# A change to a kernel

A Trainium2 kernel in raw Bass. Each change is traced through the code before it is run; then its result is given, and at the end why.

## The inputs

From the reference program:

~~~python
kernel_name = 'mk_flamingo_gated_d2_seqx_r8_573f72'
~~~

The reference program's inputs, by name, type and shape:

~~~text
x: float32 [8, 128, 512]
ctx_4096: float32 [8, 128, 512]
mask_BxSxS2_bk0: bool [8, 128, 128]
g_xattn: float32 [2]
g_ffn: float32 [2]
L0_xattn_position_bias: float32 [32, 128, 128]
L0_xattn_ln_weight: float32 [512]
L0_xattn_w_q: float32 [4096, 512]
L0_xattn_w_k: float32 [4096, 512]
L0_xattn_w_v: float32 [4096, 512]
L0_xattn_w_out: float32 [512, 4096]
L0_ffn_qweight: int32 [64, 512]
L0_ffn_qzeros: int32 [4, 64]
L0_ffn_scales: float32 [4, 512]
L0_ffn_bias: float32 [512]
L1_xattn_Wq_w: float32 [512, 512]
L1_xattn_Wq_b: float32 [512]
L1_xattn_Wk_w: float32 [512, 512]
L1_xattn_Wk_b: float32 [512]
L1_xattn_fn_w: float32 [512]
L1_xattn_qn_w: float32 [512]
L1_xattn_kn_w: float32 [512]
L1_ffn_base_W: float32 [512, 512]
L1_ffn_base_b: float32 [512]
L1_ffn_router_W: float32 [15, 512]
L1_ffn_router_b: float32 [15]
L1_ffn_A: float32 [8, 16, 512]
L1_ffn_B: float32 [8, 512, 16]
L1_ffn_expert_map: int32 [15]
~~~

## The kernel

This version passes the check below. Parts that the changes do not touch are left out, as marked.

~~~python
from contextlib import ExitStack
import concourse.bass as bass
from concourse import mybir
import numpy as np
P = 128
B = 8
D = 512
KC = D // P
TOK = B * P
HEADS = 32
GH = 4
GROUPS = HEADS // GH
NEXP = 8
RANK = 16
ER = NEXP * RANK
ROUT = 2 * NEXP - 1
RAW = 256
LORA_SCALE = 2.0
EPS_LN = 1e-5
EPS_RMS0 = 1e-5
EPS_RMS1 = 1e-6
MASKED = -1e30
CHUNKS = ["k0", "q0", "v0", "v1", "v2", "v3", "k1", "q1", "o0", "o1", "o2", "o3", "k2", "q2", "k3", "q3"]
NCH = len(CHUNKS)
SPLITS_LOOP = CHUNKS
SPLITS_FIRST = ["k0", "v0", "v1", "v2", "v3", "q0"] + CHUNKS[6:]
SLOTS = 8
VALUES = [f"v{b}" for b in range(B)]
LATER = ([f"{t}{h}{s}" for h in range(1, GH) for t in "kq" for s in "ab"]
         + [f"o{b}" for b in range(B)] + [f"p{b}" for b in range(B)])
UNITS_FIRST = ["k0a", "k0b"] + VALUES + ["q0a", "q0b"] + LATER
UNITS_LOOP = ["k0a", "k0b", "q0a", "q0b"] + VALUES + LATER
NUNIT = len(UNITS_LOOP)
RING = 4
DVE_UNITS = [u for u in UNITS_LOOP if u[0] in "op"]
NACT = NUNIT - len(DVE_UNITS)
PASSES = ((0, 0), (0, 1), (1, 0))
def build(nc, a, out):
    fp32, fp32r, i32, u8 = mybir.dt.float32, mybir.dt.float32r, mybir.dt.int32, mybir.dt.uint8
    ALU, ACT, AX = mybir.AluOpType, mybir.ActivationFunctionType, mybir.AxisListType.X
    cursor = [-(-nc.sbuf_base // 64) * 64]
    def place(name, shape, dt):
        size = int(np.prod(shape[1:])) * (1 if dt == u8 else 4)
        t = nc.alloc_sbuf_tensor_at(name, shape, dt, offset=cursor[0])
        cursor[0] += -(-size // 64) * 64
        assert cursor[0] <= nc.sbuf_usable_end, (name, cursor[0])
        return t
    acc = place("acc", [P, B, D], fp32)
# ... lines 49 to 51 left out
    tg = place("tg", [P, 4], fp32)
# ... lines 53 to 67 left out
    qt = place("qt", [P, TOK], fp32)
# ... lines 69 to 95 left out
    HB = B // 2
# ... lines 97 to 104 left out
    R_FFN, R_BQ, R_BASE = range(3)
# ... lines 106 to 122 left out
    ptw = place("ptw", [P, B, ER], fp32)
# ... lines 124 to 147 left out
    wbm = stage[:, 2, :]
    ctx = ExitStack()
    with ctx:
        bank = [ctx.enter_context(nc.psum_tensor(f"bank{i}", [P, D], fp32)) for i in range(8)]
        def sem(name):
            return ctx.enter_context(nc.semaphore(name))
        s_ident = sem("ident_in")
        s_k0 = sem("first_key_in")
        s_const = sem("const_in")
        s_var = sem("rms_steps")
        s_cin = [sem(f"ctx_in{b}") for b in range(B)]
        s_xin = [sem(f"x_in{q}") for q in range(2)]
        s_min = sem("mask_in")
        s_bias = sem("bias_in")
        s_stage = [sem(f"stage_in{i}") for i in range(SLOTS // 2)]
        s_d = sem("dve_prep")
        s_a = sem("act_prep")
        s_g = sem("pool_prep")
        s_cT = sem("ctx_transposed")
        s_xT = sem("x_transposed")
        s_css = sem("ctx_squares")
        s_chi = sem("ctx_hi")
        s_clo = sem("ctx_lo")
        s_xhi = sem("x_hi")
        s_xlo = sem("x_lo")
        s_mneg = sem("maskneg_done")
        s_h = sem("layernorm_x")
        s_xr = sem("rmsnorm_x")
# ... lines 176 to 188 left out
        s_p = sem("probs_scaled")
# ... lines 190 to 194 left out
        s_out = sem("stored")
# ... lines 196 to 210 left out
        S = {n: sem(f"t_{n}") for n in names}
        WEIGHTS = ("key", "ffn", "qry", "base", "ra")
# ... lines 213 to 221 left out
        s_cs = sem("t_ctx_in")
        s_bm1 = sem("t_bm_in")
        s_prep = sem("t_tables")
        s_quant = sem("t_dequant_steps")
        HALVES = [range(0, HB), range(HB, B)]
        part = lambda q: slice(q * HB, q * HB + HB)
        slot = lambda u, n: (u % 2, 2 + u % 2, u % HB)[n]
        ra_bank = (2, 3, 6, 7, 6, 7, 6, 7)
        base_bank = (2, 3, 0, 1)
        LAST = GROUPS - 1
        last_proj = GROUPS * NUNIT + un[f"q{GH - 1}b"] + 1
        last_unit = (GROUPS + 1) * NUNIT
        x1_done = lambda u: (LAST + 1) * len(DVE_UNITS) + dx[f"p{u}"] + 1
        def wchunk(n, c):
            if n == "ra":
                raw = stage[:, 0:2, :].rearrange("p a (b n) -> p (a b) n", b=2)[:, c, :]
                return raw, wra[:, 0, c, :], wra[:, 1, c, :]
            slot = {"key": 0, "ffn": KC, "qry": 0, "base": KC}[n]
            w = {"key": wt_a, "ffn": wt_f, "qry": wt_q, "base": wt_b}[n]
            return stage[:, slot + c, :], w[:, 0, c, :], w[:, 1, c, :]
        with nc.Block() as block:
            @block.sync
            def _(sp):
                def load(pair, slot):
                    sp.dma_start(stage[:, 2 * slot:2 * slot + 2, :], a["w0"][pair, :, :, :]).then_inc(s_stage[slot], 16)
                sp.dma_start(ident[:, :], a["ident"]).then_inc(s_ident, 16)
                for b in range(0, B, 2):
                    sp.dma_start(craw[:, b, :], a["ctx"][:, b, :]).then_inc(s_cin[b], 16)
                for j in range(1, 3):
                    load(j, j)
                for q in range(2):
                    sp.dma_start(xraw[:, 4 * q:4 * q + 4, :], a["x"][:, 4 * q:4 * q + 4, :]).then_inc(s_xin[q], 16)
                sp.dma_start(stage[:, 1, :], a["w0"][0, :, 1, :]).then_inc(s_stage[0], 16)
                sp.dma_start(masku[:, :, :], a["mask"]).then_inc(s_min, 16)
                load(3, 3)
                sp.dma_start(bias[:, :, :], a["bias"][0, :, :, :]).then_inc(s_bias, 16)
                def refill(g, first):
                    for j in ((1, 2, 0) + tuple(range(3, NCH // 2)) if first else range(NCH // 2)):
                        sp.wait_ge(s_wlo, g * NCH + max(wx_of[first][c] for c in CHUNKS[2 * j:2 * j + 2]) + 1)
                        load(g * (NCH // 2) + (j + ahead), j % ahead)
                    sp.wait_ge(s_bm, g * GH + GH)
                    sp.dma_start(bias[:, :, :], a["bias"][g + 1, :, :, :]).then_inc(s_bias, 16)
                refill(0, True)
                sp.dma_start(qw[:, :], a["qw"]).then_inc(s_dq, 16)
                sp.dma_start(zq[:, :], a["zq"]).then_inc(s_dq, 16)
                sp.dma_start(scl[:, :], a["scl"]).then_inc(s_dq, 16)
                sp.dma_start(rb[:, :], a["rb"].partition_broadcast(P)).then_inc(s_small, 16)
                sp.dma_start(emap_i[:, :], a["emap"].partition_broadcast(P)).then_inc(s_small, 16)
                sp.dma_start(experts8[:, :], a["consts"][ROUT * ROUT:].partition_broadcast(P)).then_inc(s_small, 16)
                with nc.allow_non_contiguous_dma("a column of 512 weights"):
                    sp.dma_start(fncol[:, :], a["fnw"].rearrange("(c p) -> p c", p=P)).then_inc(s_small, 16)
                with sp.Fori(1, GROUPS - 1) as g:
                    refill(g, False)
                for j in range(NCH // 2 - ahead):
                    sp.wait_ge(s_wlo, LAST * NCH + 2 * j + 2)
                    load(LAST * (NCH // 2) + j + ahead, j % ahead)
                sp.wait_ge(s_wlo, LAST * NCH + ix["o3"] + 1)
                sp.dma_start(stage[:, 0:KC, :], a["w_key"]).then_inc(s_raw["key"], 16)
                sp.wait_ge(s_s, GROUPS * 2 * GH)
                sp.wait_ge(s_raw["ffn"], KC)
                sp.dma_start(rows[:, :, :], a["rows"].partition_broadcast(P)).then_inc(s_rows, 16)
                sp.dma_start(bkr[:, :], a["bk"].partition_broadcast(P)).then_inc(s_bk, 16)
                sp.dma_start(fnw[:, :], a["fnw"].partition_broadcast(P)).then_inc(s_fnw, 16)
                sp.wait_ge(s_tlo["key"], KC)
                sp.dma_start(stage[:, 0:KC, :], a["w_qry"]).then_inc(s_raw["qry"], 16)
                sp.wait_ge(s_pv, GROUPS * 2 * GH)
                sp.dma_start(cs[:, :, :], a["ctx"]).then_inc(s_cs, 16)
                sp.wait_ge(s_tlo["ffn"], KC)
                sp.dma_start(stage[:, KC:2 * KC, :], a["w_base"]).then_inc(s_raw["base"], 16)
                sp.wait_ge(s_tlo["qry"], KC)
                sp.dma_start(stage[:, 0:2, :].rearrange("p a (b n) -> p (a b) n", b=2), a["w_ra"]).then_inc(s_raw["ra"], 16)
                sp.dma_start(wbm, a["w_bm"]).then_inc(s_bm1, 16)
                for u in range(B):
                    sp.wait_ge(S["x4"], u + 1)
                    sp.dma_start(out[u, :, :], acc[:, u, :]).then_inc(s_out, 16)
                sp.wait_ge(s_out, 16 * B)
            @block.gpsimd
            def _(pool):
                pool.memset(mhalf[:, :], -0.5).then_inc(s_g, 1)
                pool.wait_ge(s_g, 1)
                def w_lo(g, c, first=False):
                    i = ix[c]
                    kind, h = c[0], int(c[1])
                    src = stage[:, i % SLOTS, :]
                    if kind in "qk":
                        w = wq if kind == "q" else wk
                        hi, lo = (w[:, s, :, :].rearrange("p c d -> p (c d)") for s in (0, 1))
                    else:
                        hi, lo = wvo[:, 0, h, :], wvo[:, 1, h, :]
                    pool.wait_ge(s_whi, g * NCH + wx_of[first][c] + 1)
                    pool.tensor_tensor(lo, src, hi.bitcast(fp32), ALU.subtract).then_inc(s_wlo, 1)
                def biasmask(g, h):
                    if h == 0:
                        pool.wait_ge(s_bias, g * 16 + 16)
                    pool.wait_ge(s_sadd, g * 2 * GH + max(2 * h, 1))
                    pool.tensor_tensor(bm[:, h % 2, :, :], maskneg[:, :, :],
                                       bias[:, h:h + 1, :].to_broadcast([P, B, P]), ALU.add).then_inc(s_bm, 1)
                def rest(g):
                    for c in ("k1", "q1", "o0", "o1", "o2", "o3"):
                        w_lo(g, c)
                    biasmask(g, 1)
                    w_lo(g, "k2")
                    w_lo(g, "q2")
                    biasmask(g, 2)
                    w_lo(g, "k3")
                    w_lo(g, "q3")
                    biasmask(g, 3)
                values = ("v0", "v1", "v2", "v3")
                for c in ("k0",) + values:
                    w_lo(0, c, True)
                pool.wait_ge(s_d, 2 * B + 1)
                pool.tensor_tensor(rstd[:, :], vsum[:, :], mhalf[:, :], ALU.pow).then_inc(s_g, 1)
                pool.wait_ge(s_d, 2 * B + 2)
                pool.tensor_tensor(rrms[:, :], msq[:, :], mhalf[:, :], ALU.pow).then_inc(s_g, 1)
                pool.wait_ge(s_css, B)
                pool.tensor_scalar(kms[:, :], kss[:, :], 1.0 / D, EPS_RMS1, ALU.mult, ALU.add).then_inc(s_g, 1)
                pool.wait_ge(s_g, 4)
                pool.tensor_tensor(krr[:, :], kms[:, :], mhalf[:, :], ALU.pow).then_inc(s_g, 1)
                pool.wait_ge(s_mneg, 1)
                pool.wait_ge(s_xr, B)
                w_lo(0, "q0", True)
                biasmask(0, 0)
                rest(0)
                def group(g):
                    w_lo(g, "k0")
                    w_lo(g, "q0")
                    biasmask(g, 0)
                    for c in values:
                        w_lo(g, c)
                    rest(g)
                with pool.Fori(1, LAST) as g:
                    group(g)
                group(LAST)
                def split_lo(n, c):
                    raw, hi, lo = wchunk(n, c)
                    pool.wait_ge(s_thi[n], c + 1)
                    pool.tensor_tensor(lo, raw, hi.bitcast(fp32), ALU.subtract).then_inc(s_tlo[n], 1)
                def norm(u, n):
                    one = slice(u, u + 1)
                    pool.wait_ge(S[f"ag{n}"], u + 1)
                    pool.tensor_scalar(ve1[:, one], mv1[:, u, 1:2], EPS_LN, None, ALU.add).then_inc(S[f"ve{n}"], 1)
                    pool.wait_ge(S[f"ve{n}"], u + 1)
                    pool.tensor_tensor(rs1[:, one], ve1[:, one], mhalf[:, 0:1], ALU.pow).then_inc(S[f"rs{n}"], 1)
                    pool.wait_ge(S[f"rs{n}"], u + 1)
                    pool.tensor_scalar(nmr[:, one], mv1[:, u, 0:1], rs1[:, one], -1.0, ALU.mult, ALU.mult).then_inc(S[f"nr{n}"], 1)
                def key_root(u):
                    one = slice(u, u + 1)
                    pool.wait_ge(S["k_ss"], u + 1)
                    pool.tensor_scalar(k2ms[:, one], k2ss[:, one], 1.0 / D, EPS_RMS1, ALU.mult, ALU.add).then_inc(S["k_ms"], 1)
                    pool.wait_ge(S["k_ms"], u + 1)
                    pool.tensor_tensor(k2rr[:, one], k2ms[:, one], mhalf[:, 0:1], ALU.pow).then_inc(S["k_rr"], 1)
                def query_root(u):
                    one = slice(u, u + 1)
                    pool.wait_ge(S["q_ss"], u + 1)
                    pool.tensor_scalar(qms[:, one], qss[:, one], D * EPS_RMS1, None, ALU.add).then_inc(S["q_ms"], 1)
                    pool.wait_ge(S["q_ms"], u + 1)
                    pool.tensor_tensor(qsc[:, one], qms[:, one], mhalf[:, 0:1], ALU.pow).then_inc(S["q_rr"], 1)
                def add_row(u, row, xn, done):
                    pool.wait_ge(S["rows"], 2)
                    pool.wait_ge(S[xn], u + 1)
                    pool.tensor_tensor(acc[:, u, :], acc[:, u, :], rows[:, row, :], ALU.add).then_inc(S[done], 1)
                def features(u):
                    pool.wait_ge(s_cs, 16)
                    pool.wait_ge(s_fnw, 16)
                    pool.tensor_tensor(cs[:, u, :], cs[:, u, :], fnw[:, :], ALU.mult).then_inc(S["cs"], 1)
                for c in range(KC):
                    split_lo("key", c)
                for c in range(KC):
                    split_lo("ffn", c)
                norm(0, 0)
                norm(1, 0)
                split_lo("qry", 0)
                split_lo("qry", 1)
                key_root(0)
                norm(2, 0)
# ... lines 397 to 433 left out
            def _(act):
# ... lines 435 to 438 left out
                def context_hi(b):
                    act.wait_ge(s_cT, b + 1)
                    act.activation(ct[:, 0, :, b * P:(b + 1) * P], bank[b][:, :].rearrange("p (c t) -> p c t", c=KC),
                                   ACT.Copy).then_inc(s_chi, 1)
                def context_squares(b):
                    if b >= 2:
                        act.wait_ge(s_css, b - 1)
                    act.activation(qt[:, half(b % 2)], craw[:, b, :], ACT.Square,
                                   accum_out=kss[:, b:b + 1]).then_inc(s_css, 1)
                def w_hi(g, c, first):
                    i, un = ix[c], un_of[first]
                    kind, h = c[0], int(c[1])
                    if first and c == "k0":
                        act.wait_ge(s_k0, 16)
                    else:
                        act.wait_ge(s_stage[i // 2 % ahead], g * 32 + 16 * (i // 2 // ahead) + 16)
                    if kind in "qk":
                        last = un[f"{kind}{h - 1}b"] + NUNIT if h else un_of[False][f"{kind}{GH - 1}b"]
                        hi = (wq if kind == "q" else wk)[:, 0, :, :].rearrange("p c d -> p (c d)")
                    else:
                        last = un[f"v{B - 1}"] + NUNIT if kind == "o" else un[f"{'p' if h == GH - 1 else 'o'}{B - 1}"]
                        hi = wvo[:, 0, h, :]
                    act.wait_ge(s_unit, g * NUNIT + last + 1)
                    act.activation(hi, stage[:, i % SLOTS, :], ACT.Copy).then_inc(s_whi, 1)
                def empty(g, u, first):
                    i = un_of[first][u]
                    act.wait_ge(s_unit, g * NUNIT + NUNIT + i + 1)
                    if u[0] == "v":
                        dst = vals[:, int(u[1]), :]
                    else:
                        dst = (qt if u[0] == "q" else kt)[:, half("ab".index(u[2]))]
                    act.activation(dst, bank[i % RING][:, :], ACT.Copy).then_inc(s_aev, 1)
                def exps(g, h, halves):
                    for s in halves:
                        act.wait_ge(s_nmax, g * 2 * GH + 2 * h + s + 1)
                        for b in range(4 * s, 4 * s + 4):
                            act.activation(prob[:, b, :], prob[:, b, :], ACT.Exp, bias=nmax[:, b:b + 1],
                                           accum_out=esum[:, b:b + 1]).then_inc(s_exp, 1)
                def ao_hi(g, h):
                    for s in range(2):
                        act.wait_ge(s_pv, g * 2 * GH + 2 * h + s + 1)
                        act.activation(ao[:, h, 0, half(s)], bank[6 + s][:, :], ACT.Copy).then_inc(s_aohi, 1)
                def x_hi(b):
                    act.wait_ge(s_xT, b + 1)
                    for c in range(KC):
                        act.activation(xt[:, 0, c, b * P:(b + 1) * P], bank[4 + b % 4][:, c * P:(c + 1) * P],
                                       ACT.Copy, scale=cols[:, 0, c:c + 1]).then_inc(s_xhi, 1)
# ... lines 486 to 505 left out
                def key_scaled(c):
                    raw, hi, lo = wchunk("key", c)
                    act.wait_ge(s_raw["key"], 16)
                    act.wait_ge(s_small, 64)
                    act.activation(raw, raw, ACT.Copy, scale=fncol[:, c:c + 1]).then_inc(s_scaled, 1)
# ... lines 511 to 523 left out
                def group(g, first, last=False):
                    if first:
                        begin()
                    else:
                        for c in ("k0", "q0", "v0", "v1", "v2", "v3"):
                            w_hi(g, c, first)
                        empty(g, "k0a", first)
                        empty(g, "k0b", first)
                        w_hi(g, "k1", first)
                    if first:
                        for b in range(B):
                            if b >= B - 2:
                                for x in range(4):
                                    x_hi(4 * (b - B + 2) + x)
                            empty(g, f"v{b}", first)
                        empty(g, "q0a", first)
                        empty(g, "q0b", first)
                        w_hi(g, "q1", first)
                        for j in range(GH):
                            w_hi(g, f"o{j}", first)
                        exps(g, 0, range(2))
                    else:
                        empty(g, "q0a", first)
                        empty(g, "q0b", first)
                        w_hi(g, "q1", first)
                        for b in range(B):
                            empty(g, f"v{b}", first)
                            if b in (2, 3):
                                exps(g, 0, [b - 2])
                        for j in range(GH):
                            w_hi(g, f"o{j}", first)
                    for h in range(1, GH):
                        empty(g, f"k{h}a", first)
                        empty(g, f"k{h}b", first)
                        if h < GH - 1:
                            w_hi(g, f"k{h + 1}", first)
                        empty(g, f"q{h}a", first)
                        if last and h == 2:
                            for c in range(KC):
                                key_scaled(c)
                        empty(g, f"q{h}b", first)
                        if h < GH - 1:
                            w_hi(g, f"q{h + 1}", first)
                        ao_hi(g, h - 1)
                        exps(g, h, range(2))
                    if last:
                        for c in range(KC):
                            act.wait_ge(s_scaled, c + 1)
                            split_hi("key", c)
                        for c in range(KC):
                            split_hi("ffn", c)
                    ao_hi(g, GH - 1)
# ... lines 576 to 594 left out
                def hi(u, n):
                    act.wait_ge(S[f"T{n}"], u + 1)
                    act.activation(tt[:, slot(u, n), 0, :, :], bank[4 + u % 2][:, :].rearrange("p (c t) -> p c t", c=KC),
                                   ACT.Copy).then_inc(S[f"hi{n}"], 1)
                def key_squares(u):
                    act.wait_ge(S["k_b"], u + 1)
                    if u:
                        act.wait_ge(S["k_ss"], u)
                    act.activation(junk[:, :], kraw[:, u % HB, :], ACT.Square, accum_out=k2ss[:, u:u + 1]).then_inc(S["k_ss"], 1)
                def key_normed(u):
                    act.wait_ge(S["k_rr"], u + 1)
                    act.activation(kraw[:, u % HB, :], kraw[:, u % HB, :], ACT.Copy, scale=k2rr[:, u:u + 1]).then_inc(S["k_n"], 1)
                def query_squares(u):
                    act.wait_ge(S["q_b"], u + 1)
                    act.wait_ge(S["k_ss"] if u == 0 else S["q_ss"], B if u == 0 else u)
                    act.activation(junk[:, :], qbr[:, u % 2, :], ACT.Square, accum_out=qss[:, u:u + 1]).then_inc(S["q_ss"], 1)
                def query_out(u):
                    act.wait_ge(S["q_T"], u + 1)
                    if u >= 2:
                        act.wait_ge(S["s_mm"], u - 1)
                    act.activation(qtr[:, u % 2, :, :], bank[6][:, :].rearrange("p (c t) -> p c t", c=KC),
                                   ACT.Copy).then_inc(S["q_out"], 1)
# ... lines 617 to 622 left out
                def probs_out(u):
                    act.wait_ge(S["p_T"], u + 1)
                    if u >= 2:
                        act.wait_ge(S["pv"], u - 1)
                    act.activation(ptw[:, u % 2, :], bank[7][:, 0:P], ACT.Copy, scale=krr[:, u:u + 1]).then_inc(S["p_out"], 1)
                def ra_out(u):
                    act.wait_ge(S["ra"], u + 1)
                    act.activation(raq[:, u, 0:ER + ROUT], bank[ra_bank[u]][:, 0:ER + ROUT], ACT.Copy).then_inc(S["ra_out"], 1)
                def router_exp(q):
                    act.wait_ge(S["router"], 9 * q + 3)
                    act.activation(rt[:, 1, part(q), :], rt[:, 0, part(q), :], ACT.Exp).then_inc(S["lg_exp"], 1)
                def weighted_out(q):
                    act.wait_ge(S["hw_T"], q + 1)
                    act.activation(ptw[:, part(q), :], bank[4 + q][:, :].rearrange("p (u e) -> p u e", u=HB),
                                   ACT.Copy).then_inc(S["hw_out"], 1)
# ... lines 638 to 709 left out
                hi(7, 2)
                ra_out(5)
                ra_out(6)
                weighted_out(0)
                ra_out(7)
                router_exp(1)
                weighted_out(1)
            @block.vector
            def _(dve):
                dve.sem_inc(s_dev, len(DVE_UNITS))
                dve.sem_inc(s_sadd, 2)
                dve.sem_inc(s_aolo, 2)
                for b in range(B):
                    dve.wait_ge(s_chi, b + 1)
                    dve.tensor_tensor(ct[:, 1, :, b * P:(b + 1) * P], bank[b][:, :].rearrange("p (c t) -> p c t", c=KC),
                                      ct[:, 0, :, b * P:(b + 1) * P].bitcast(fp32), ALU.subtract).then_inc(s_clo, 1)
                for b in range(B):
                    if b % 4 == 0:
                        dve.wait_ge(s_xin[b // 4], 16)
# ... lines 729 to 732 left out
                dve.wait_ge(s_d, 2 * B)
                dve.tensor_scalar(vsum[:, :], mv[:, :, 1], EPS_LN, None, ALU.add).then_inc(s_d, 1)
                dve.wait_ge(s_min, 16)
                dve.tensor_copy(maskf[:, :, :], masku[:, :, :]).then_inc(s_mf, 1)
                dve.wait_ge(s_g, 2)
                dve.tensor_tensor(msq[:, :], rstd[:, :], rstd[:, :], ALU.mult).then_inc(s_var, 1)
                dve.wait_ge(s_var, 1)
                dve.tensor_tensor(rscale[:, :], msq[:, :], mv[:, :, 1], ALU.mult).then_inc(s_var, 1)
                dve.wait_ge(s_var, 2)
                dve.tensor_scalar(msq[:, :], rscale[:, :], EPS_RMS0, None, ALU.add).then_inc(s_d, 1)
                dve.wait_ge(s_mf, 1)
                dve.tensor_scalar(maskneg[:, :, :], maskf[:, :, :], 1.0, -MASKED, ALU.subtract, ALU.mult).then_inc(s_mneg, 1)
                dve.wait_ge(s_g, 3)
                dve.tensor_tensor(rscale[:, :], rstd[:, :], rrms[:, :], ALU.mult).then_inc(s_var, 1)
                dve.wait_ge(s_css, B)
                dve.wait_ge(s_var, 3)
                for b in range(B):
                    dve.tensor_scalar(xnorm[:, b, :], xraw[:, b, :], mv[:, b, 0:1], rscale[:, b:b + 1],
                                      ALU.subtract, ALU.mult).then_inc(s_xr, 1)
                for b in range(B):
                    dve.wait_ge(s_xhi, b * KC + KC)
# ... lines 754 to 793 left out
                def pt_out(g, h):
                    for s in range(2):
                        dve.wait_ge(s_pt, g * 2 * GH + 2 * h + s + 1)
                        dve.tensor_copy(pt[:, 4 * s:4 * s + 4, :],
                                        bank[6 + s][:, :].rearrange("p (b k) -> p b k", b=4)).then_inc(s_pte, 1)
                def ao_lo(g, h):
                    for s in range(2):
                        dve.wait_ge(s_aohi, g * 2 * GH + 2 * h + s + 1)
                        dve.tensor_tensor(ao[:, h, 1, half(s)], bank[6 + s][:, :], ao[:, h, 0, half(s)].bitcast(fp32),
                                          ALU.subtract).then_inc(s_aolo, 1)
# ... lines 804 to 809 left out
                def group(g, last):
                    for h in range(GH):
                        softmax_in(g, h)
                        if h == 3:
                            add_out(g, "o0")
                            add_out(g, "o1")
                        softmax_out(g, h, 0)
                        if h == 3:
                            add_out(g, "o2")
                        softmax_out(g, h, 1)
                        if last and h == 0:
                            zeros()
                            router_tables()
                        if last and h in (1, 2):
                            dequant(2 * h - 2)
                        if h == 3:
                            add_out(g, "o3")
                        pt_out(g, h)
                        if last and h in (1, 2):
                            dequant(2 * h - 1)
                        if h == 3:
                            add_out(g, "o4")
                            add_out(g, "o5")
                        ao_lo(g, h)
# ... lines 834 to 872 left out
                def lo(u, n):
                    dve.wait_ge(S[f"hi{n}"], u + 1)
                    dve.tensor_tensor(tt[:, slot(u, n), 1, :, :], bank[4 + u % 2][:, :].rearrange("p (c t) -> p c t", c=KC),
                                      tt[:, slot(u, n), 0, :, :].bitcast(fp32), ALU.subtract).then_inc(S[f"lo{n}"], 1)
# ... lines 877 to 883 left out
                def key_out(u):
                    dve.wait_ge(S["k_T"], u + 1)
                    dve.tensor_tensor(kt1[:, u, :, :], bank[6 + u % 2][:, :].rearrange("p (c t) -> p c t", c=KC),
                                      qkcol[:, :].unsqueeze(2).to_broadcast([P, KC, P]), ALU.mult).then_inc(S["k_out"], 1)
                def gated(u, b, scalar, sig, done):
                    dve.wait_ge(S[sig], u + 1)
                    dve.scalar_tensor_tensor(out=acc[:, u, :], in0=bank[b][:, :], scalar=scalar, in1=acc[:, u, :],
                                             op0=ALU.mult, op1=ALU.add).then_inc(S[done], 1)
                def x2(u):
                    dve.wait_ge(S["rsf"], u + 1)
                    gated(u, u % 2, tg[:, 2:3], "y0", "x2")
                def query(u):
                    dve.wait_ge(S["q_mm"], u + 1)
                    if u >= 2:
                        dve.wait_ge(S["q_T"], u - 1)
                        dve.wait_ge(S["q_ss"], u - 1)
                    dve.tensor_tensor(qbr[:, u % 2, :], bank[2 + u % 2][:, :], rows[:, R_BQ, :], ALU.add).then_inc(S["q_b"], 1)
                def scores_max(u):
                    one = slice(u, u + 1)
# ... lines 903 to 906 left out
                    dve.scalar_tensor_tensor(out=nm1[:, one], in0=nm1[:, one], scalar=-1.0, in1=qsc[:, one],
                                             op0=ALU.mult, op1=ALU.mult).then_inc(S["s_neg"], 1)
                def scores_sum(u):
                    one = slice(u, u + 1)
                    dve.wait_ge(S["s_exp"], u + 1)
                    dve.reciprocal(rc1[:, one], es1[:, one]).then_inc(S["s_rc"], 1)
                    dve.wait_ge(S["s_rc"], u + 1)
                    dve.tensor_scalar(rg1[:, one], rc1[:, one], tg[:, 1:2], None, ALU.mult).then_inc(S["s_rg"], 1)
                def x3(u):
                    dve.wait_ge(S["s_rg"], u + 1)
                    gated(u, 1, rg1[:, u:u + 1], "pv", "x3")
                def x4(u):
                    dve.wait_ge(S["rsb"], u + 1)
                    gated(u, base_bank[u % HB], tg[:, 3:4], "o_mm2", "x4")
                def logits(q):
                    us = part(q)
                    bc = [P, HB, ROUT]
                    dve.wait_ge(S["ra_out"], (q + 1) * HB)
                    dve.tensor_tensor(rt[:, 0, us, :], raq[:, us, ER:ER + ROUT], rb[:, :].unsqueeze(1).to_broadcast(bc),
                                      ALU.add).then_inc(S["router"], 1)
                    dve.wait_ge(S["router"], 9 * q + 1)
                    dve.tensor_reduce(nm1[:, us], rt[:, 0, us, :], AX, ALU.max).then_inc(S["router"], 1)
                    dve.wait_ge(S["router"], 9 * q + 2)
                    dve.tensor_tensor(rt[:, 0, us, :], rt[:, 0, us, :], nm1[:, us].unsqueeze(2).to_broadcast(bc),
                                      ALU.subtract).then_inc(S["router"], 1)
                def largest(q):
                    us = part(q)
                    ex = rt[:, 1, us, :]
                    dve.wait_ge(S["lg_exp"], q + 1)
                    dve.tensor_reduce(es1[:, us], ex, AX, ALU.add).then_inc(S["router"], 1)
                    dve.wait_ge(S["router"], 9 * q + 4)
                    dve.reciprocal(rc1[:, us], es1[:, us]).then_inc(S["router"], 1)
                    dve.wait_ge(S["router"], 9 * q + 5)
                    dve.tensor_tensor(ex, ex, rc1[:, us].unsqueeze(2).to_broadcast([P, HB, ROUT]), ALU.mult).then_inc(S["router"], 1)
                    dve.wait_ge(S["router"], 9 * q + 6)
                    for u in HALVES[q]:
                        dve.max(top8[:, u, :], rt[:, 1, u, :]).then_inc(S["top"], 1)
                def adapters(q):
                    us = part(q)
                    for i, u in enumerate(HALVES[q]):
                        dve.wait_ge(S["top"], 2 * HB * q + i + 1)
                        dve.match_replace(rt[:, 3, u, :], top8[:, u, :], rt[:, 1, u, :], 0.0).then_inc(S["top"], 1)
                    dve.wait_ge(S["top"], 2 * HB * q + 2 * HB)
                    dve.tensor_tensor(rt[:, 2, us, :], rt[:, 1, us, :], rt[:, 3, us, :], ALU.subtract).then_inc(S["router"], 1)
                    dve.wait_ge(S["router"], 9 * q + 7)
                    dve.tensor_tensor(wexp[:, :], onehot[:, :, :].unsqueeze(1).to_broadcast([P, HB, NEXP, ROUT]),
                                      rt[:, 2, us, :].unsqueeze(2).to_broadcast([P, HB, NEXP, ROUT]), ALU.mult).then_inc(S["router"], 1)
                    dve.wait_ge(S["router"], 9 * q + 8)
                    dve.tensor_reduce(wsum[:, us, :], wexp[:, :], AX, ALU.add).then_inc(S["router"], 1)
                    dve.wait_ge(S["router"], 9 * q + 9)
                    for u in HALVES[q]:
                        dve.tensor_tensor(hwt[:, u, :].rearrange("p (e r) -> p e r", e=NEXP),
                                          raq[:, u, 0:ER].rearrange("p (e r) -> p e r", e=NEXP),
                                          wsum[:, u, :].unsqueeze(2).to_broadcast([P, NEXP, RANK]), ALU.mult).then_inc(S["hw"], 1)
                with dve.Fori(0, LAST) as g:
                    group(g, False)
# ... lines 963 to 968 left out
                for row, g in ((R_FFN, 2), (R_BASE, 3)):
                    dve.tensor_scalar(rows[:, row, :], rows[:, row, :], tg[:, g:g + 1], None, ALU.mult).then_inc(S["rows"], 1)
                add_out(LAST, "o6")
                add_out(LAST, "o7")
                def x1(u):
                    add_out(LAST, f"p{u}", to=u)
# ... lines 975 to 1037 left out
                lo(3, 2)
                x3(6)
                stats1(6, 2)
                x3(7)
                stats1(7, 2)
                logits(0)
                lo(4, 2)
                largest(0)
                lo(5, 2)
                adapters(0)
                lo(6, 2)
                lo(7, 2)
                x4(0)
                x4(1)
                logits(1)
                x4(2)
                x4(3)
                largest(1)
                adapters(1)
                for u in HALVES[1]:
                    x4(u)
            @block.tensor
            def _(pe):
                pe.sem_inc(s_unit, NUNIT)
                pe.wait_ge(s_ident, 16)
                def context_transposed(b):
                    pe.wait_ge(s_cin[b], 16)
                    for c in range(KC):
                        mm = pe.transpose(bank[b][:, c * P:(c + 1) * P], craw[:, b, c * P:(c + 1) * P], ident[:, :])
                    mm.then_inc(s_cT, 1)
                for b in range(6):
                    context_transposed(b)
                def last_context():
                    for b in (6, 7):
                        context_transposed(b)
                def x_transposed(b):
                    pe.wait_ge(s_xr, b + 1)
                    if b >= 4:
                        pe.wait_ge(s_xlo, (b - 3) * KC)
                    for c in range(KC):
                        mm = pe.transpose(bank[4 + b % 4][:, c * P:(c + 1) * P], xnorm[:, b, c * P:(c + 1) * P], ident[:, :])
                    mm.then_inc(s_xT, 1)
                def bank_free(g, u, first=False):
                    i = un_of[first][u]
                    before = units_of[first][i - RING]
# ... lines 1083 to 1085 left out
                    else:
                        pe.wait_ge(s_aev, g * NACT + ax_of[first][before] + 1)
                def weights(g, c, first=False):
                    pe.wait_ge(s_wlo, g * NCH + wx_of[first][c] + 1)
                def proj(g, kind, h, s, first, midway=None):
# ... lines 1091 to 1150 left out
                def group(g, first, last=False):
                    for s in range(2):
                        if first:
                            pe.wait_ge(s_clo, 4 * s + 4)
                        proj(g, "k", 0, s, first, last_context if first and s == 0 else None)
                    if first:
                        for b in range(B):
                            if b >= B - 2:
                                for x in range(4):
                                    x_transposed(4 * (b - B + 2) + x)
                            value(g, b, first)
                    for s in range(2):
                        if first:
                            pe.wait_ge(s_xlo, (s + 1) * 4 * KC)
                        proj(g, "q", 0, s, first)
                    if first:
                        scores(g, 0, first)
                    else:
                        for b in range(B):
                            value(g, b, first)
                            if b == 0:
                                scores(g, 0, first)
                    for h in range(1, GH):
                        proj(g, "k", h, 0, first)
                        proj(g, "k", h, 1, first)
                        proj(g, "q", h, 0, first)
                        transposes(g, h - 1)
                        proj(g, "q", h, 1, first)
                        attend(g, h - 1, first)
                        scores(g, h, first)
                    for b in range(4):
                        project(g, f"o{b}", [0, 1, 2])
                    transposes(g, GH - 1)
                    for b in (4, 5):
                        project(g, f"o{b}", [0, 1, 2])
                    attend(g, GH - 1, first)
                    for b in (6, 7):
                        project(g, f"o{b}", [0, 1, 2])
                    for b in range(B):
                        project(g, f"p{b}", [GH - 1], b if last and b >= HB else None)
# ... lines 1191 to 1194 left out
                def turned(b, src, done):
                    for c in range(KC):
                        mm = pe.transpose(bank[b][:, c * P:(c + 1) * P], src[:, c * P:(c + 1) * P], ident[:, :])
                    mm.then_inc(S[done], 1)
# ... lines 1199 to 1204 left out
                def T(u, n):
                    pe.wait_ge(S[f"xn{n}"], u + 1)
                    if u >= 2:
                        pe.wait_ge(S[f"lo{n}"], u - 1)
                    elif n:
                        pe.wait_ge(S[f"lo{n - 1}"], 7 + u)
                    else:
                        pe.wait_ge(s_dev, x1_done(4 + u))
                    turned(4 + u % 2, xnr[:, slot(u, n), :], f"T{n}")
                def product(u, n, b, w, width, done, last=True):
                    pe.wait_ge(S[f"lo{n}"], u + 1)
                    multiplied(b, width, lambda i, c: tt[:, slot(u, n), i, c, :], w, done, last)
                def keys(u):
                    if u == 0:
                        pe.wait_ge(s_tlo["key"], KC)
                    if u < 2:
                        pe.wait_ge(s_dev, x1_done(2 + u))
                    else:
                        pe.wait_ge(S["k_b"], u - 1)
                    multiplied(2 + u % 2, D, lambda i, c: ct[:, i, c, u * P:(u + 1) * P], wt_a, "k_mm")
# ... lines 1225 to 1279 left out
                def adapters(u):
                    if u == 0:
                        pe.wait_ge(s_tlo["ra"], KC)
                    if u < 2:
                        pe.wait_ge(S["q_b"], 7 + u)
                    elif u == 2:
                        pe.wait_ge(S["q_out"], B)
                    elif u == 3:
                        pe.wait_ge(S["p_out"], B)
                    else:
                        pe.wait_ge(S["ra_out"], u - 1)
                    product(u, 2, ra_bank[u], wra, RAW, "ra")
                def base(u):
                    if u == 0:
                        pe.wait_ge(s_tlo["base"], KC)
                    if u < 2:
                        pe.wait_ge(S["ra_out"], u + 1)
                    elif u == 2:
                        pe.wait_ge(S["s_exp"], B)
                    elif u == 3:
                        pe.wait_ge(S["x3"], B)
                    else:
                        pe.wait_ge(S["x4"], u - 3)
                    product(u, 2, base_bank[u % HB], wt_b, D, "o_mm", last=False)
                def weighted_turned(q):
                    pe.wait_ge(S["hw"], (q + 1) * HB)
                    pe.wait_ge(S["lo2"], 7 + q)
                    for i, u in enumerate(HALVES[q]):
                        mm = pe.transpose(bank[4 + q][:, i * P:(i + 1) * P], hwt[:, u, :], ident[:, :])
                    mm.then_inc(S["hw_T"], 1)
                def experts(u):
                    pe.wait_ge(S["hw_out"], u // HB + 1)
                    if u == 0:
                        pe.wait_ge(s_bm1, 16)
                    pe.matmul(bank[base_bank[u % HB]][:, :], ptw[:, u, :], wbm, start=False, stop=True).then_inc(S["o_mm2"], 1)
                keys(0)
                keys(1)
                T(0, 0)
                T(1, 0)
                keys(2)
                for u in range(B):
                    ffn(u)
                    if u < 6:
                        T(u + 2, 0)
                    else:
# ... lines 1325 to 1374 left out
                adapters(6)
                weighted_turned(0)
                adapters(7)
                for u in HALVES[0]:
                    experts(u)
                base(4)
                base(5)
                base(6)
                weighted_turned(1)
                base(7)
                for u in HALVES[1]:
                    experts(u)
def kernel(**inputs):
    import concourse.bacc as _bacc
    from concourse.bass_utils import run_bass_kernel_spmd as _run
    x = {k: np.asarray(v) for k, v in inputs.items()}
    lay = {}
    def head_major(w):
        return w.reshape(HEADS, P, KC, P).transpose(0, 3, 2, 1).reshape(HEADS, P, D)
    wq, wk = head_major(x["L0_xattn_w_q"]), head_major(x["L0_xattn_w_k"])
    wv = x["L0_xattn_w_v"].reshape(GROUPS, GH * P, KC, P).transpose(0, 2, 3, 1)
    wo = x["L0_xattn_w_out"].reshape(D, GROUPS, GH, P).transpose(1, 2, 3, 0)
    src = {"q": wq.reshape(GROUPS, GH, P, D), "k": wk.reshape(GROUPS, GH, P, D), "v": wv, "o": wo}
    w0 = np.stack([src[c[0]][:, int(c[1])] for c in CHUNKS], axis=1)
    lay["w0"] = w0.reshape(GROUPS * NCH // 2, 2, P, D).transpose(0, 2, 1, 3)
    lay["bias"] = x["L0_xattn_position_bias"].reshape(GROUPS, GH, P, P).transpose(0, 2, 1, 3)
    lay["x"] = x["x"].transpose(1, 0, 2)
    lay["ctx"] = x["ctx_4096"].transpose(1, 0, 2)
    lay["mask"] = x["mask_BxSxS2_bk0"].transpose(1, 0, 2)
    lay["gates"] = np.concatenate([x["g_xattn"], x["g_ffn"]])
    lay["cols"] = np.stack([x[k].reshape(KC, P).T for k in
                            ("L0_xattn_ln_weight", "L1_xattn_qn_w", "L1_xattn_kn_w")], axis=1)
    lay["ident"] = np.eye(P, dtype=np.float32)
    inner = lambda w: w.reshape(w.shape[0], KC, P).transpose(2, 1, 0)
    lay["w_key"] = inner(x["L1_xattn_Wk_w"])
    lay["w_qry"] = inner(x["L1_xattn_Wq_w"])
    lay["w_base"] = inner(x["L1_ffn_base_W"])
    lay["w_ra"] = inner(np.concatenate([x["L1_ffn_A"].reshape(ER, D), x["L1_ffn_router_W"],
                                        np.zeros((RAW - ER - ROUT, D), np.float32)]))
    lay["w_bm"] = x["L1_ffn_B"].transpose(0, 2, 1).reshape(ER, D)
    lay["rows"] = np.stack([x[k] for k in ("L0_ffn_bias", "L1_xattn_Wq_b", "L1_ffn_base_b")])
    lay["fnw"] = x["L1_xattn_fn_w"]
    lay["bk"] = x["L1_xattn_Wk_b"]
    lay["rb"] = x["L1_ffn_router_b"]
    lay["emap"] = x["L1_ffn_expert_map"]
    lay["consts"] = np.concatenate([np.tril(np.ones((ROUT, ROUT), np.float32), -1).ravel(),
                                    np.arange(NEXP, dtype=np.float32)])
    lay["qw"] = np.tile(x["L0_ffn_qweight"], (2, 1))
    rep = P // 2 // KC
    lay["zq"] = np.tile(np.repeat(x["L0_ffn_qzeros"], rep, axis=0), (2, 1))
    lay["scl"] = np.tile(np.repeat(x["L0_ffn_scales"], rep, axis=0), (2, 1))
    nc = _bacc.Bacc("TRN2", target_bir_lowering=False, num_devices=1)
    arrays, aps = {}, {}
    for k, v in lay.items():
        v = np.ascontiguousarray(v)
        arrays[f"in_{k}"] = v
        dt = mybir.dt.uint8 if v.dtype == bool else mybir.dt.from_np(v.dtype)
        aps[k] = nc.dram_tensor(f"in_{k}", v.shape, dt, kind="ExternalInput").ap()
    out = nc.dram_tensor("out_0", (B, P, D), mybir.dt.float32, kind="ExternalOutput").ap()
    build(nc, aps, out)
    r = _run(nc, [arrays], core_ids=[0])
    return r.results[0]["out_0"]
~~~

## The check

Each version is built for the chip and then run in the instruction-level simulator with its race detector on. The run must end, and the outputs must be finite and agree with the reference within bounds. A version can fail by a data race, a semaphore race, a deadlock, NaN or inf, wrong values, a read of memory that it has not written, or a refusal by the build. The simulator fills memory that was never written with NaN and refuses most reads of bytes that still belong to an earlier tile. The race detector takes semaphore waits and drains, with what follows from them, as order. Queue order serves between TensorE's matmuls and transposes, except in the row-tile case below; on another engine it does not order a compute instruction's write after an earlier compute instruction's read, whatever the distance. It also counts as data races, when nothing orders them, two engines on one PSUM bank and 32-partition quadrant, reads included; two matmuls from different row tiles of one tiling mode into one bank and quadrant; and two Pool instructions in which different Q7 cores both read or both write the same 16 partitions, the cores being counted from each operand's start partition. A wait on an engine's compute instruction covers its earlier compute instructions. Most reads of SBUF or PSUM bytes last written under another tensor's name are refused, padding included.

## Change 1, to the kernel above

~~~diff
--- before.py
+++ after.py
@@ -23,7 +23,7 @@
 CHUNKS = ["k0", "q0", "v0", "v1", "v2", "v3", "k1", "q1", "o0", "o1", "o2", "o3", "k2", "q2", "k3", "q3"]
 NCH = len(CHUNKS)
 SPLITS_LOOP = CHUNKS
-SPLITS_FIRST = ["k0", "v0", "v1", "v2", "v3", "q0"] + CHUNKS[6:]
+SPLITS_FIRST = ["k0", "v0", "v1", "v2", "v3", "q0", "k1", "q1", "k2", "o0", "o1", "o2", "o3", "q2", "k3", "q3"]
 SLOTS = 8
 VALUES = [f"v{b}" for b in range(B)]
 LATER = ([f"{t}{h}{s}" for h in range(1, GH) for t in "kq" for s in "ab"]
@@ -163,6 +163,7 @@
         s_d = sem("dve_prep")
         s_a = sem("act_prep")
         s_g = sem("pool_prep")
+        s_warm = sem("zeros_in")
         s_cT = sem("ctx_transposed")
         s_xT = sem("x_transposed")
         s_css = sem("ctx_squares")
@@ -228,6 +229,7 @@
         slot = lambda u, n: (u % 2, 2 + u % 2, u % HB)[n]
         ra_bank = (2, 3, 6, 7, 6, 7, 6, 7)
         base_bank = (2, 3, 0, 1)
+        cols2 = lambda s: slice(s * 256, s * 256 + 256)
         LAST = GROUPS - 1
         last_proj = GROUPS * NUNIT + un[f"q{GH - 1}b"] + 1
         last_unit = (GROUPS + 1) * NUNIT
@@ -291,10 +293,13 @@
                 sp.wait_ge(s_tlo["qry"], KC)
                 sp.dma_start(stage[:, 0:2, :].rearrange("p a (b n) -> p (a b) n", b=2), a["w_ra"]).then_inc(s_raw["ra"], 16)
                 sp.dma_start(wbm, a["w_bm"]).then_inc(s_bm1, 16)
-                for u in range(B):
+                for u in range(B - 1):
                     sp.wait_ge(S["x4"], u + 1)
                     sp.dma_start(out[u, :, :], acc[:, u, :]).then_inc(s_out, 16)
-                sp.wait_ge(s_out, 16 * B)
+                for s in range(2):
+                    sp.wait_ge(S["x4"], B + s)
+                    sp.dma_start(out[B - 1, :, cols2(s)], acc[:, B - 1, cols2(s)]).then_inc(s_out, 16)
+                sp.wait_ge(s_out, 16 * (B + 1))
             @block.gpsimd
             def _(pool):
                 pool.memset(mhalf[:, :], -0.5).then_inc(s_g, 1)
@@ -316,15 +321,22 @@
                     pool.wait_ge(s_sadd, g * 2 * GH + max(2 * h, 1))
                     pool.tensor_tensor(bm[:, h % 2, :, :], maskneg[:, :, :],
                                        bias[:, h:h + 1, :].to_broadcast([P, B, P]), ALU.add).then_inc(s_bm, 1)
-                def rest(g):
-                    for c in ("k1", "q1", "o0", "o1", "o2", "o3"):
-                        w_lo(g, c)
-                    biasmask(g, 1)
-                    w_lo(g, "k2")
-                    w_lo(g, "q2")
+                def rest(g, first=False):
+                    w_lo(g, "k1", first)
+                    w_lo(g, "q1", first)
+                    if first:
+                        pool.wait_ge(s_p, 2)
+                        biasmask(g, 1)
+                        w_lo(g, "k2", first)
+                    for j in range(GH):
+                        w_lo(g, f"o{j}", first)
+                    if not first:
+                        biasmask(g, 1)
+                        w_lo(g, "k2")
+                    w_lo(g, "q2", first)
                     biasmask(g, 2)
-                    w_lo(g, "k3")
-                    w_lo(g, "q3")
+                    w_lo(g, "k3", first)
+                    w_lo(g, "q3", first)
                     biasmask(g, 3)
                 values = ("v0", "v1", "v2", "v3")
                 for c in ("k0",) + values:
@@ -341,7 +353,7 @@
                 pool.wait_ge(s_xr, B)
                 w_lo(0, "q0", True)
                 biasmask(0, 0)
-                rest(0)
+                rest(0, True)
                 def group(g):
                     w_lo(g, "k0")
                     w_lo(g, "q0")
@@ -384,6 +396,7 @@
                     pool.wait_ge(s_cs, 16)
                     pool.wait_ge(s_fnw, 16)
                     pool.tensor_tensor(cs[:, u, :], cs[:, u, :], fnw[:, :], ALU.mult).then_inc(S["cs"], 1)
+                pool.wait_ge(s_p, GROUPS * 2 * GH)
                 for c in range(KC):
                     split_lo("key", c)
                 for c in range(KC):
@@ -539,8 +552,6 @@
                         empty(g, "q0a", first)
                         empty(g, "q0b", first)
                         w_hi(g, "q1", first)
-                        for j in range(GH):
-                            w_hi(g, f"o{j}", first)
                         exps(g, 0, range(2))
                     else:
                         empty(g, "q0a", first)
@@ -557,6 +568,9 @@
                         empty(g, f"k{h}b", first)
                         if h < GH - 1:
                             w_hi(g, f"k{h + 1}", first)
+                        if first and h == 1:
+                            for j in range(GH):
+                                w_hi(g, f"o{j}", first)
                         empty(g, f"q{h}a", first)
                         if last and h == 2:
                             for c in range(KC):
@@ -716,6 +730,7 @@
                 weighted_out(1)
             @block.vector
             def _(dve):
+                dve.memset(qt[:, 0:P], 0.0).then_inc(s_warm, 1)
                 dve.sem_inc(s_dev, len(DVE_UNITS))
                 dve.sem_inc(s_sadd, 2)
                 dve.sem_inc(s_aolo, 2)
@@ -918,6 +933,12 @@
                 def x4(u):
                     dve.wait_ge(S["rsb"], u + 1)
                     gated(u, base_bank[u % HB], tg[:, 3:4], "o_mm2", "x4")
+                def x4_half(s):
+                    u = B - 1
+                    dve.wait_ge(S["rsb"], B)
+                    dve.wait_ge(S["o_mm2"], B + s)
+                    dve.scalar_tensor_tensor(out=acc[:, u, cols2(s)], in0=bank[base_bank[u % HB]][:, cols2(s)], scalar=tg[:, 3:4],
+                                             in1=acc[:, u, cols2(s)], op0=ALU.mult, op1=ALU.add).then_inc(S["x4"], 1)
                 def logits(q):
                     us = part(q)
                     bc = [P, HB, ROUT]
@@ -941,13 +962,15 @@
                     dve.wait_ge(S["router"], 9 * q + 6)
                     for u in HALVES[q]:
                         dve.max(top8[:, u, :], rt[:, 1, u, :]).then_inc(S["top"], 1)
-                def adapters(q):
+                def remaining(q):
                     us = part(q)
                     for i, u in enumerate(HALVES[q]):
                         dve.wait_ge(S["top"], 2 * HB * q + i + 1)
                         dve.match_replace(rt[:, 3, u, :], top8[:, u, :], rt[:, 1, u, :], 0.0).then_inc(S["top"], 1)
                     dve.wait_ge(S["top"], 2 * HB * q + 2 * HB)
                     dve.tensor_tensor(rt[:, 2, us, :], rt[:, 1, us, :], rt[:, 3, us, :], ALU.subtract).then_inc(S["router"], 1)
+                def adapters(q):
+                    us = part(q)
                     dve.wait_ge(S["router"], 9 * q + 7)
                     dve.tensor_tensor(wexp[:, :], onehot[:, :, :].unsqueeze(1).to_broadcast([P, HB, NEXP, ROUT]),
                                       rt[:, 2, us, :].unsqueeze(2).to_broadcast([P, HB, NEXP, ROUT]), ALU.mult).then_inc(S["router"], 1)
@@ -1044,8 +1067,9 @@
                 lo(4, 2)
                 largest(0)
                 lo(5, 2)
+                remaining(0)
+                lo(6, 2)
                 adapters(0)
-                lo(6, 2)
                 lo(7, 2)
                 x4(0)
                 x4(1)
@@ -1053,20 +1077,30 @@
                 x4(2)
                 x4(3)
                 largest(1)
+                remaining(1)
                 adapters(1)
-                for u in HALVES[1]:
+                for u in range(HB, B - 1):
                     x4(u)
+                x4_half(0)
+                x4_half(1)
             @block.tensor
             def _(pe):
                 pe.sem_inc(s_unit, NUNIT)
-                pe.wait_ge(s_ident, 16)
+                pe.wait_ge(s_warm, 1)
                 def context_transposed(b):
                     pe.wait_ge(s_cin[b], 16)
                     for c in range(KC):
                         mm = pe.transpose(bank[b][:, c * P:(c + 1) * P], craw[:, b, c * P:(c + 1) * P], ident[:, :])
                     mm.then_inc(s_cT, 1)
+                def warm(n):
+                    for _ in range(n):
+                        pe.matmul(bank[7][:, 0:P], qt[:, 0:P], qt[:, 0:P], start=True, stop=True)
+                warm(10)
+                pe.wait_ge(s_ident, 16)
                 for b in range(6):
                     context_transposed(b)
+                    if b < 4:
+                        warm(2)
                 def last_context():
                     for b in (6, 7):
                         context_transposed(b)
@@ -1312,6 +1346,11 @@
                     if u == 0:
                         pe.wait_ge(s_bm1, 16)
                     pe.matmul(bank[base_bank[u % HB]][:, :], ptw[:, u, :], wbm, start=False, stop=True).then_inc(S["o_mm2"], 1)
+                def experts_half(s):
+                    u = B - 1
+                    pe.wait_ge(S["hw_out"], 2)
+                    pe.matmul(bank[base_bank[u % HB]][:, cols2(s)], ptw[:, u, :], wbm[:, cols2(s)],
+                              start=False, stop=(s == 1)).then_inc(S["o_mm2"], 1)
                 keys(0)
                 keys(1)
                 T(0, 0)
@@ -1381,9 +1420,11 @@
                 base(5)
                 base(6)
                 weighted_turned(1)
+                for u in range(HB, B - 1):
+                    experts(u)
                 base(7)
-                for u in HALVES[1]:
-                    experts(u)
+                experts_half(0)
+                experts_half(1)
 def kernel(**inputs):
     import concourse.bacc as _bacc
     from concourse.bass_utils import run_bass_kernel_spmd as _run
~~~

### Trace

1. The diff, hunk by hunk.
- `SPLITS_FIRST`: `k2` moves ahead of `o0`..`o3`; touches the first-group counts of `s_whi`, `s_wlo`.
- New semaphore `s_warm`.
- `cols2(s)`: columns 0:256 and 256:512.
- SP: the store of `acc[:, 7, :]` becomes two halves, waits `S["x4"]` ≥ 8, 9; final `s_out` ≥ 144.
- Pool `rest`: takes `first`; in group 0 waits `s_p` ≥ 2, then `biasmask(0,1)`, `k2`, `o0`..`o3`.
- `rest(0, True)`.
- Pool: `s_p` ≥ 64 before `split_lo("key", ·)`.
- ACT: first-group `w_hi(o*)` move from before `exps(0,0)` to after `w_hi("k2")`.
- DVE: `memset(qt[:, 0:P])`, increments `s_warm`.
- DVE `x4_half`: reads `bank[1]` halves, writes `acc[:, 7]`.
- DVE `adapters` split into `remaining` and `adapters`; `lo(6,2)` falls between them; `x4(7)` replaced by the halves.
- PE: waits `s_warm`; `warm` matmuls read `qt[:, 0:P]`, write `bank[7][:, 0:128]`; `s_ident` wait moves down.
- PE `experts_half`; `experts(4..6)` move before `base(7)`.

2. First-group split order. ACT order after the change: `q1`, then at h=1 `k2`, `o0`..`o3`, then `q2`, `k3`, `q3`. Pool order: k0, v0..v3, q0, k1, q1, k2, o0..o3, q2, k3, q3. Both match `SPLITS_FIRST`: k1=6, q1=7, k2=8, o0..o3=9..12, q2=13, k3=14, q3=15. `begin` and the definitions of `wx_of`, `ahead` are left out; the printed loads use four `s_stage` slots.

3. Can the staging deadlock with `k2` early? `k2` is `CHUNKS[12]`, pair 6, stage slot 2; `w_hi` waits `s_stage[2]` ≥ 16·(6//4)+16 = 32. `refill(0, True)` runs j = 1, 2, 0, 3: j=1 (v0, v1) loads pair 5, j=2 (v2, v3) waits `s_wlo` ≥ 5 and loads pair 6, j=0 (k0, q0) waits ≥ 6 and loads pair 4. Pair 6 depends only on the k0 and v splits, which precede `k2` everywhere. The `max(...)` keeps every stage slot guarded until both its chunks are split, and no cycle forms.

4. Pool's `s_p` ≥ 2 in group 0. `s_p` is raised in `softmax_out`, which is left out. The second `softmax_out(0,0,·)` follows `exps(0,0)`, which follows `scores(0,0)`; these need the k0, q0, v splits and `biasmask(0,0)`, all ahead of the wait in Pool's order. On ACT `exps(g,0)` now stands before `w_hi("k2")`, so it does not sit behind anything Pool withholds. PE needs `s_wlo` ≥ 9 for k2 only at h=2 and the o chunks after h=3. `w_hi(o*)` waits `s_unit` for `v7`, done early. The wait `s_p` ≥ 64 = 8·2·4 precedes the tail splits; the last softmax uses `biasmask(LAST,3)`, already issued. Both waits can be met, given two increments per head.

5. The warm matmuls' operand. The memset writes `qt[:, 0:128]` under the name `qt`, and `pe.wait_ge(s_warm, 1)` precedes the first read; fp32 SBUF operands, PSUM output of 128 columns, `start=True`. `bank[7]` is later written by `context_transposed(7)` on the same TensorE queue, and ACT reads it after `s_cT` ≥ 8, which covers the earlier matmuls. The `s_ident` wait still precedes the first transpose. These places close.

6. Who else writes `qt[:, 0:128]` at that time? `context_squares(b)` does `act.activation(qt[:, half(b % 2)], craw[:, b, :], ACT.Square, ...)`. The input is 512 wide, so `half(0)` covers 512 columns of the 1024; `half` is left out, and one of the two halves holds columns 0:128 (by the use in `empty`, "a" = `half(0)`). Squares for b = 0, 2, 4, 6 write it. The printed wait inside is only `s_css` ≥ b−1 for b ≥ 2. ACT never waits on `s_warm`.

7. Is that write ordered against the warm reads? The calls are in `begin`, which is left out. PE order: warm×10, T0 (`s_cT`=1), warm×2, T1, warm×2, T2, warm×2, T3 (`s_cT`=4), warm×2, T4 (`s_cT`=5), T5. The last warm read is covered only by `s_cT` ≥ 5 or a later PE increment. For safety, the first square into that half must come after `context_hi(4)` in ACT's order. In the other direction, a square before that point is followed by warm reads with no PE wait on `s_css`: PE waits there only on `s_cin[b]` and `s_ident`. If squares are interleaved with `context_hi(b)` the race is real and early; if all follow the `context_hi` calls it is closed. The printed lines do not decide it.

8. The tail counts. `S["o_mm2"]`: experts 0..6 give 1..7, the halves 8 and 9. `x4_half(s)` waits B+s = 8, 9. `S["x4"]`: 1..7, then 8, 9; SP waits 8, 9 and then 16·9 = 144 for nine DMAs. `base(7)` waits `x4` ≥ 4; of the experts, `x4(2)`, `x4(3)` need none past 3. `experts(4..6)` wait `hw_out` ≥ 2, needing `weighted_turned(1)`, which precedes them. `router` counts stay 9 per half: `remaining` gives the seventh, `adapters` waits 9q+7. `base(7)` opens bank 1 with `last=False`; each half accumulates on columns `base(7)` wrote. The counts agree.

9. Do the halves collide in PSUM? Both use `base_bank[7 % 4]` = bank 1, all 128 partitions. `experts_half(0)` writes columns 0:256 and raises `o_mm2` to 8. `x4_half(0)` waits `o_mm2` ≥ 8 and reads `bank[1][:, 0:256]`. `experts_half(1)` waits only `hw_out` ≥ 2 and writes `bank[1][:, 256:512]`. No wait on `S["x4"]` ≥ 8 precedes that matmul, and `x4_half(0)` does not wait for 9. Its other wait, `rsb` ≥ 8, and the earlier DVE waits (`o_mm2` ≥ 7 in `x4(6)`) cannot cover it: `experts_half(1)` is the last PE instruction and its only increment is the ninth. The Trainium skill, "PSUM — Partial Sum Buffer", states that a TensorE write and a VectorE read on one bank and quadrant collide even at disjoint columns, and the check counts two engines on one bank and quadrant as a data race. The pair is unordered on every schedule.

10. The remaining place: the two stores read `acc[:, 7, cols2(s)]` after `x4` ≥ 8+s; the first store's columns are disjoint from what `x4_half(1)` writes in SBUF, so that overlap is harmless.

11. Weighing. The counts, the split order and the new Pool waits show no deadlock. The DVE read of bank 1 against the PE write of its other half is an unordered pair fixed by printed lines. The `qt` warm reads against `context_squares` would be met far earlier but hang on lines left out; that fault would be of the same kind. The forecast is a data race, at the latest the bank 1 conflict between `x4_half(0)` and `experts_half(1)`.

Verdict before the run: it fails with a data race (chance of passing: 6 in 100).

### Result

The version failed with a data race.

~~~text
PsumBankConflict: PSUM bank conflict (core 0): DVE READ(bank1) and the earlier PE WRITE(bank1) both use PSUM bank 1, partitions 0-31, and nothing orders them: the earlier instruction is PE instruction #4627 and engine DVE is only synchronized with PE instructions through #4626.
Prior Instruction I-5897 :  PE Matmult wait:S[t_hw_out]>=2 out=[dt.float32@bank1_set+256:[[512, 128], [1, 256]]] in=[dt.float32@stage_50_set+1280:[[4096, 128], [1, 256]], dt.float32@ptw_106_set+896:[[1024, 128], [1, 128]]] start_tensor_calc=False stop_tensor_calc=True tile_size=(128, 128) tile_position=(0, 0)  update:S[t_o_mm2]++1
Current Instruction I-2956 : DVE TensorScalarPtr wait:S[t_o_mm2]>=8 out=[dt.float32@acc_49_set+3584:[[4096, 128], [1, 256]]] in=[dt.float32@bank1_set:[[512, 128], [1, 256]], dt.float32@tg_53_set+3:[[4, 128], [1, 1]], dt.float32@acc_49_set+3584:[[4096, 128], [1, 256]]] op0=AluOpType.mult reverse0=False op1=AluOpType.add reverse1=False apply_transpose=False is_tensor_scalar_addr=False is_scalar_tensor_tensor=True is_tensor_tensor_scan=False negate_second_output=False  update:S[t_x4]++1
~~~

## Trying a fix

Step 9 found it: I-5897, PE #4627, is `experts_half(1)`, and I-2956 is `x4_half(0)`, whose wait for 8 reaches only #4626, `experts_half(0)`. Waiting for 9 in both halves orders the reads without delaying the second matmul behind a VectorE read.

~~~diff
--- before.py
+++ after.py
@@ -937,5 +937,5 @@
                     u = B - 1
                     dve.wait_ge(S["rsb"], B)
-                    dve.wait_ge(S["o_mm2"], B + s)
+                    dve.wait_ge(S["o_mm2"], B + 1)
                     dve.scalar_tensor_tensor(out=acc[:, u, cols2(s)], in0=bank[base_bank[u % HB]][:, cols2(s)], scalar=tg[:, 3:4],
                                              in1=acc[:, u, cols2(s)], op0=ALU.mult, op1=ALU.add).then_inc(S["x4"], 1)
~~~

The increments of `o_mm2` end at 9 with `experts_half(1)`, the last PE write to bank 1, so both halves read after it and after the stop flag. That matmul waits only for `hw_out`, so no cycle forms; `x4` still reaches 8 and 9, and the two stores stay split. The failing pair sits at the end of the program, so little is left for it to hide; left-out lines and the numerical comparison are the remaining risk. Chance of passing: 91 in 100.

The patched version passed the check.

The run confirms the cure: with both halves waiting for nine, no VectorE read of bank 1 can meet the second matmul. It does not prove the other hunks one by one, and the patched version was not run on a chip. It gives up the overlap of `x4_half(0)` with `experts_half(1)`; the split matmuls, the split evacuation and the two stores stay. The printed code shows no other place to mend.

## Why change 1 failed

The deciding rule is in the message and in the Trainium skill, "PSUM — Partial Sum Buffer": two engines must not use one bank and 32-partition quadrant at once, even at disjoint columns. The two agree.

Before the change, one matmul, `experts(7)`, finished the bank and carried the eighth increment, so the wait in `gated` covered the last PE write there.

On a chip the run would go wrong when the two overlap in time: that page reports an error status, and that colliding readers mostly get wrong data.

The trace in hindsight. The forecast was right, and step 9 decided it. Steps 3, 4, 6 and 7 rested on left-out lines (`ahead`, `wx_of`, `softmax_out`, `half`, `begin`). The second suspicion, the `warm` reads of `qt[:, 0:P]` against `context_squares` in steps 6 and 7, is settled for the check: the patched version keeps the `warm` matmuls and passed, so the detector found them ordered, likely by the order of calls or the waits in `begin`. The same pass shows that the new Pool waits on `s_p` and the first-group split order do not deadlock in the simulator; on a chip these were not run.

To carry over. When a PSUM result is split into column halves so that evacuation overlaps the next matmul, check whether the halves share a bank and quadrant. If they do, the read and the matmul that writes the other half must be ordered, here by a reader's wait that covers that matmul, because disjoint columns do not separate the two engines.
